# Earlier scheduling of the two weight-product matmuls (lw and pe), with new PSUM placements and the waits that go with them

A Trainium2 kernel in raw Bass, reviewed for correctness before it was run.

## The reference

~~~python
import numpy as np
import jax
import jax.numpy as jnp
def _softmax(x, axis=-1):
    return jax.nn.softmax(x, axis=axis)
def _gelu(x):
    return jax.nn.gelu(x, approximate=True)
def _silu(x):
    return jax.nn.silu(x)
def _sigmoid(x):
    return jax.nn.sigmoid(x)
def _layernorm(x, axis=-1, eps=1e-05):
    m = jnp.mean(x, axis=axis, keepdims=True)
    v = jnp.var(x, axis=axis, keepdims=True)
    return (x - m) / jnp.sqrt(v + eps)
def _scatter_add(tgt, idx, src, axis=0):
    return tgt.at[idx].add(src)
def _segment_sum(src, seg, n):
    return jax.ops.segment_sum(src, seg, n)
kernel_name = 'mk_vit_tower_d1_tok_img1024_r4_d2c3ae'
def setup_inputs(seed: int=0):
    np.random.seed(seed)
    _w = jnp.asarray
    def _rec_inputs():
        import jax
        import jax.numpy as jnp
        _rk = jax.random.key(seed)
        x = -0.000222058 + 0.999998 * jax.random.normal(jax.random.fold_in(_rk, 1), (16, 3, 96, 96), jnp.float32)
        return x
    x = _rec_inputs()
    def _L0_tok_setup():
        import jax, jax.numpy as jnp
        import numpy as np
        P = 16
        C = 3
        D = 256
        def _patchify(x, p):
            B, Cc, H, W = x.shape
            gh, gw = (H // p, W // p)
            x = x.reshape(B, Cc, gh, p, gw, p)
            x = x.transpose(0, 2, 4, 1, 3, 5)
            return x.reshape(B, gh * gw, Cc * p * p)
        key = jax.random.key(seed)
        k1, k2, k3, k4, k5 = jax.random.split(key, 5)
        patch_dim = C * P * P
        s1 = 1.0 / np.sqrt(patch_dim)
        s2 = 1.0 / np.sqrt(D)
        return {'x': jax.random.normal(k1, (32, C, 128, 128), dtype=jnp.float32), 'W1': jax.random.uniform(k2, (patch_dim, D), jnp.float32, -s1, s1), 'b1': jax.random.uniform(k3, (D,), jnp.float32, -s1, s1), 'W2': jax.random.uniform(k4, (D, D), jnp.float32, -s2, s2), 'b2': jax.random.uniform(k5, (D,), jnp.float32, -s2, s2)}
    _L0_tok_all = _L0_tok_setup()
    _L0_tok_in = {k: v for k, v in _L0_tok_all.items() if k in ('W1', 'b1', 'W2', 'b2')}
    del _L0_tok_all
    def _L0_attn_setup():
        import jax, jax.numpy as jnp
        import numpy as np
        import math
        B, S, D = (4, 512, 256)
        H, DEG, DH, BUS, SLOTS = (8, 4, 32, 128, 64)
        EPS = 1.1920929e-07
        def _rms(x, w):
            return x * jax.lax.rsqrt(jnp.mean(x * x, axis=-1, keepdims=True) + EPS) * w
        key = jax.random.key(seed)
        ks = jax.random.split(key, 20)
        g = lambda k, shape, s=0.02: jax.random.normal(k, shape, jnp.float32) * s
        return {'x': jax.random.normal(ks[0], (B, S, D), jnp.float32), 'w_norm_in': jnp.ones((D,), jnp.float32), 'w_norm_out': jnp.ones((D,), jnp.float32), 'router_w1': g(ks[1], (D, D // 2)), 'router_w2': g(ks[2], (D // 2, 3)), 'router_b2': jnp.full((3,), 0.5, jnp.float32), 'ttt_w1': g(ks[3], (D, D // 4)), 'ttt_b1': jnp.zeros((D // 4,), jnp.float32), 'ttt_w2': g(ks[4], (D // 4, H * DEG)), 'ttt_b2': jnp.zeros((H * DEG,), jnp.float32), 'lambdas': jnp.array([0.9995, 0.9995, 0.997, 0.997, 0.995, 0.995, 0.97, 0.95], jnp.float32), 'slr_wq1': g(ks[5], (D, DH)), 'slr_wq2': g(ks[6], (D, DH)), 'slr_wk1': g(ks[7], (D, DH)), 'slr_wk2': g(ks[8], (D, DH)), 'slr_wv': g(ks[9], (D, DH)), 'slr_wo': g(ks[10], (DH, D)), 'slr_lam': jnp.array(0.5, jnp.float32), 'landmarks': g(ks[11], (SLOTS, D), 0.5), 'mix_w': g(ks[12], (2 * D, D)), 'bus_compress': g(ks[13], (D, BUS)), 'bus_expand': g(ks[14], (BUS, D)), 'bus_publish': g(ks[15], (BUS, BUS))}
    _L0_attn_all = _L0_attn_setup()
    _L0_attn_in = {k: v for k, v in _L0_attn_all.items() if k in ('w_norm_in', 'w_norm_out', 'router_w1', 'router_w2', 'router_b2', 'ttt_w1', 'ttt_b1', 'ttt_w2', 'ttt_b2', 'lambdas', 'slr_wq1', 'slr_wq2', 'slr_wk1', 'slr_wk2', 'slr_wv', 'slr_wo', 'slr_lam', 'landmarks', 'mix_w', 'bus_compress', 'bus_expand', 'bus_publish')}
    del _L0_attn_all
    def _L0_ffn_setup():
        import jax, jax.numpy as jnp
        import numpy as np
        import math
        BETA = 0.9
        THRESHOLD = 1.0
        NUM_STEPS = 5
        ALPHA = 2.0
        @jax.custom_vjp
        def spike_fn(u):
            return (u > 0).astype(u.dtype)
        def _spike_fwd(u):
            return (spike_fn(u), u)
        def _spike_bwd(u, g):
            s = jnp.pi / 2.0 * ALPHA * u
            return (g * (ALPHA / 2.0) / (1.0 + s * s),)
        spike_fn.defvjp(_spike_fwd, _spike_bwd)
        key = jax.random.key(seed)
        k1, k2, k3 = jax.random.split(key, 3)
        n_embd = 256
        x = jax.random.normal(k1, (4, 512, n_embd), dtype=jnp.float32)
        W_fc = jax.random.normal(k2, (4 * n_embd, n_embd), dtype=jnp.float32) / math.sqrt(n_embd)
        W_proj = jax.random.normal(k3, (n_embd, 4 * n_embd), dtype=jnp.float32) / math.sqrt(4 * n_embd)
        return {'x': x, 'W_fc': W_fc, 'W_proj': W_proj}
    _L0_ffn_all = _L0_ffn_setup()
    _L0_ffn_in = {k: v for k, v in _L0_ffn_all.items() if k in ('W_fc', 'W_proj')}
    del _L0_ffn_all
    return {'x': x, 'L0_tok_W1': _L0_tok_in['W1'], 'L0_tok_b1': _L0_tok_in['b1'], 'L0_tok_W2': _L0_tok_in['W2'], 'L0_tok_b2': _L0_tok_in['b2'], 'L0_attn_w_norm_in': _L0_attn_in['w_norm_in'], 'L0_attn_w_norm_out': _L0_attn_in['w_norm_out'], 'L0_attn_router_w1': _L0_attn_in['router_w1'], 'L0_attn_router_w2': _L0_attn_in['router_w2'], 'L0_attn_router_b2': _L0_attn_in['router_b2'], 'L0_attn_ttt_w1': _L0_attn_in['ttt_w1'], 'L0_attn_ttt_b1': _L0_attn_in['ttt_b1'], 'L0_attn_ttt_w2': _L0_attn_in['ttt_w2'], 'L0_attn_ttt_b2': _L0_attn_in['ttt_b2'], 'L0_attn_lambdas': _L0_attn_in['lambdas'], 'L0_attn_slr_wq1': _L0_attn_in['slr_wq1'], 'L0_attn_slr_wq2': _L0_attn_in['slr_wq2'], 'L0_attn_slr_wk1': _L0_attn_in['slr_wk1'], 'L0_attn_slr_wk2': _L0_attn_in['slr_wk2'], 'L0_attn_slr_wv': _L0_attn_in['slr_wv'], 'L0_attn_slr_wo': _L0_attn_in['slr_wo'], 'L0_attn_slr_lam': _L0_attn_in['slr_lam'], 'L0_attn_landmarks': _L0_attn_in['landmarks'], 'L0_attn_mix_w': _L0_attn_in['mix_w'], 'L0_attn_bus_compress': _L0_attn_in['bus_compress'], 'L0_attn_bus_expand': _L0_attn_in['bus_expand'], 'L0_attn_bus_publish': _L0_attn_in['bus_publish'], 'L0_ffn_W_fc': _L0_ffn_in['W_fc'], 'L0_ffn_W_proj': _L0_ffn_in['W_proj']}
def reference(x, L0_tok_W1, L0_tok_b1, L0_tok_W2, L0_tok_b2, L0_attn_w_norm_in, L0_attn_w_norm_out, L0_attn_router_w1, L0_attn_router_w2, L0_attn_router_b2, L0_attn_ttt_w1, L0_attn_ttt_b1, L0_attn_ttt_w2, L0_attn_ttt_b2, L0_attn_lambdas, L0_attn_slr_wq1, L0_attn_slr_wq2, L0_attn_slr_wk1, L0_attn_slr_wk2, L0_attn_slr_wv, L0_attn_slr_wo, L0_attn_slr_lam, L0_attn_landmarks, L0_attn_mix_w, L0_attn_bus_compress, L0_attn_bus_expand, L0_attn_bus_publish, L0_ffn_W_fc, L0_ffn_W_proj):
    import jax
    import jax.numpy as jnp
    def _L0_tok_ref(x, W1, b1, W2, b2):
        import jax, jax.numpy as jnp
        import numpy as np
        P = 16
        C = 3
        D = 256
        def _patchify(x, p):
            B, Cc, H, W = x.shape
            gh, gw = (H // p, W // p)
            x = x.reshape(B, Cc, gh, p, gw, p)
            x = x.transpose(0, 2, 4, 1, 3, 5)
            return x.reshape(B, gh * gw, Cc * p * p)
        patches = _patchify(x, P)
        h = jax.nn.silu(jnp.einsum('blk,kd->bld', patches, W1) + b1)
        return jnp.einsum('bld,de->ble', h, W2) + b2
    def _L0_attn_ref(x, w_norm_in, w_norm_out, router_w1, router_w2, router_b2, ttt_w1, ttt_b1, ttt_w2, ttt_b2, lambdas, slr_wq1, slr_wq2, slr_wk1, slr_wk2, slr_wv, slr_wo, slr_lam, landmarks, mix_w, bus_compress, bus_expand, bus_publish):
        import jax, jax.numpy as jnp
        import numpy as np
        import math
        B, S, D = (4, 512, 256)
        H, DEG, DH, BUS, SLOTS = (8, 4, 32, 128, 64)
        EPS = 1.1920929e-07
        def _rms(x, w):
            return x * jax.lax.rsqrt(jnp.mean(x * x, axis=-1, keepdims=True) + EPS) * w
        b, s, d = x.shape
        hd = d // H
        residual = x
        xn = _rms(x, w_norm_in)
        route_in = xn.mean(axis=1)
        logits = jax.nn.silu(route_in @ router_w1) @ router_w2 + router_b2
        probs = jax.nn.softmax(logits, axis=-1)
        p_medium, p_full = (probs[:, 1], probs[:, 2])
        ttt = (jax.nn.silu(route_in @ ttt_w1 + ttt_b1) @ ttt_w2 + ttt_b2).reshape(b, H, DEG)
        ttt_scale = 0.1 * jnp.tanh(ttt)
        xh = xn.reshape(b, s, H, hd).transpose(1, 0, 2, 3)
        lam = lambdas[None, :, None]
        def ema_step(state, xt):
            state = lam * state + (1.0 - lam) * xt
            return (state, state)
        _, ys = jax.lax.scan(ema_step, jnp.zeros((b, H, hd), x.dtype), xh)
        ssm_out = ys.transpose(1, 0, 2, 3).reshape(b, s, d)
        q1, q2 = (xn @ slr_wq1, xn @ slr_wq2)
        k1, k2 = (xn @ slr_wk1, xn @ slr_wk2)
        v = xn @ slr_wv
        sc = 1.0 / math.sqrt(DH)
        a1 = jax.nn.softmax(jnp.einsum('bqd,bkd->bqk', q1, k1) * sc, axis=-1)
        a2 = jax.nn.softmax(jnp.einsum('bqd,bkd->bqk', q2, k2) * sc, axis=-1)
        ctx = jnp.einsum('bqk,bkd->bqd', a1 - slr_lam * a2, v)
        slr_out = ctx @ slr_wo
        mixed = ssm_out + (p_medium + p_full)[:, None, None] * slr_out
        qy = xn[:, -1:, :]
        kk = jnp.broadcast_to(landmarks[None], (b, SLOTS, d))
        attn = jax.nn.softmax(jnp.einsum('bqd,bkd->bqk', qy, kk) / math.sqrt(d), axis=-1)
        arc_ctx = jnp.einsum('bqk,bkd->bqd', attn, kk)
        mixed = mixed.at[:, -1:, :].add(p_full[:, None, None] * arc_ctx)
        out = jnp.concatenate([mixed, xn], axis=-1) @ mix_w
        out = residual + _rms(out, w_norm_out)
        summary = out.mean(axis=1, keepdims=True) @ bus_compress
        published = summary @ bus_publish
        aw = jax.nn.softmax(jnp.einsum('bqd,bkd->bqk', summary, published) / math.sqrt(BUS), axis=-1)
        context = jnp.einsum('bqk,bkd->bqd', aw, published)
        out = out + 0.1 * (context @ bus_expand)
        return out
    def _L0_ffn_ref(x, W_fc, W_proj):
        import jax, jax.numpy as jnp
        import numpy as np
        import math
        BETA = 0.9
        THRESHOLD = 1.0
        NUM_STEPS = 5
        ALPHA = 2.0
        @jax.custom_vjp
        def spike_fn(u):
            return (u > 0).astype(u.dtype)
        def _spike_fwd(u):
            return (spike_fn(u), u)
        def _spike_bwd(u, g):
            s = jnp.pi / 2.0 * ALPHA * u
            return (g * (ALPHA / 2.0) / (1.0 + s * s),)
        spike_fn.defvjp(_spike_fwd, _spike_bwd)
        h = jnp.square(jax.nn.relu(jnp.einsum('bsd,fd->bsf', x, W_fc)))
        y = jnp.einsum('bsf,df->bsd', h, W_proj)
        def step(mem, _):
            reset = jax.lax.stop_gradient(spike_fn(mem - THRESHOLD))
            mem_new = BETA * mem + y - reset * THRESHOLD
            spk = spike_fn(mem_new - THRESHOLD)
            return (mem_new, spk)
        mem0 = jnp.zeros_like(y)
        _, spks = jax.lax.scan(step, mem0, None, length=NUM_STEPS)
        return jnp.sum(spks, axis=0) / NUM_STEPS
    h = _L0_tok_ref(x, L0_tok_W1, L0_tok_b1, L0_tok_W2, L0_tok_b2)
    h = h + _L0_attn_ref(_layernorm(h, axis=-1), L0_attn_w_norm_in, L0_attn_w_norm_out, L0_attn_router_w1, L0_attn_router_w2, L0_attn_router_b2, L0_attn_ttt_w1, L0_attn_ttt_b1, L0_attn_ttt_w2, L0_attn_ttt_b2, L0_attn_lambdas, L0_attn_slr_wq1, L0_attn_slr_wq2, L0_attn_slr_wk1, L0_attn_slr_wk2, L0_attn_slr_wv, L0_attn_slr_wo, L0_attn_slr_lam, L0_attn_landmarks, L0_attn_mix_w, L0_attn_bus_compress, L0_attn_bus_expand, L0_attn_bus_publish)
    h = h + _L0_ffn_ref(_layernorm(h, axis=-1), L0_ffn_W_fc, L0_ffn_W_proj)
    return h
_drawn_inputs = setup_inputs
def setup_inputs(seed=0):
    import zlib
    import numpy as np
    out = dict(_drawn_inputs(seed))
    spreads = {'L0_attn_w_norm_in': (1.0, 0.2),
     'L0_attn_w_norm_out': (1.0, 0.2),
     'L0_attn_router_b2': (0.5, 0.6),
     'L0_attn_ttt_b1': (0.0, 0.1),
     'L0_attn_ttt_b2': (0.0, 0.1)}
    factors = {'L0_attn_router_w1': 8.0,
     'L0_attn_router_w2': 8.0,
     'L0_attn_slr_wq1': 8.0,
     'L0_attn_slr_wq2': 8.0,
     'L0_attn_slr_wk1': 8.0,
     'L0_attn_slr_wk2': 8.0,
     'L0_attn_slr_wv': 8.0,
     'L0_attn_slr_wo': 8.0,
     'L0_attn_landmarks': 8.0,
     'L0_attn_bus_compress': 8.0,
     'L0_attn_bus_expand': 8.0,
     'L0_attn_bus_publish': 8.0}
    for name, (base, spread) in spreads.items():
        noise = np.random.default_rng([zlib.crc32(name.encode()), seed]).standard_normal(out[name].shape)
        drawn = base * np.exp(spread * noise) if base else spread * noise
        out[name] = jnp.asarray(drawn.astype(out[name].dtype))
    for name, factor in factors.items():
        out[name] = (out[name] * factor).astype(out[name].dtype)
    return out
~~~

## The kernel before

This version passed the check below.

Parts that the change does not touch are left out, as marked.

~~~python
from contextlib import ExitStack
import numpy as np
import concourse.bass as bass
from concourse import mybir
ALU = mybir.AluOpType
ACT = mybir.ActivationFunctionType
F32 = mybir.dt.float32
F32R = mybir.dt.float32r
AX = mybir.AxisListType
P = 128
D = 256
DF = D // P
B = 16
GRID = 6
S = GRID * GRID
T = B * S
PATCH = 16
KP = 3 * PATCH * PATCH // P
DH = 32
SLOTS = 64
BUS = 128
F = 1024
MF = F // P
PAIR = 2 * S
NPAIR = B // 2
HALF = 64
HEADS = 8
EPS_LN = 1e-5
EPS_RMS = 1.1920929e-07
BETA, THRESHOLD, NUM_STEPS = 0.9, 1.0, 5
G_IMAGES = (10, 6)
G_TILES = (3, 2)
G_FIRST = (0, G_IMAGES[0])
G_TOKENS = tuple(n * S for n in G_IMAGES)
G_AT = (0, G_TOKENS[0])
NG = len(G_IMAGES)
NB = max(G_IMAGES)
NT = sum(G_TILES)
GT = max(G_TOKENS)
TILES = [(g, G_AT[g] + j * (G_TOKENS[g] // G_TILES[g]), G_TOKENS[g] // G_TILES[g])
         for g in range(NG) for j in range(G_TILES[g])]
TILES_OF = [[t for t, tile in enumerate(TILES) if tile[0] == g] for g in range(NG)]
PAIRS_OF = [range(G_FIRST[g] // 2, (G_FIRST[g] + G_IMAGES[g]) // 2) for g in range(NG)]
NBUF = 3
FILL = (3, 1, 3, 2)
WARM = 9
WC = 512
W2_AT, B2_AT = 0, DF * D
PACK_A = B2_AT + D
VEC = 3 * DF + 3 + 1
QK_AT = 0
V_AT = QK_AT + DF * P
R1_AT = V_AT + DF * DH
LW_AT = R1_AT + DF * P
R2_AT = LW_AT + DF * (SLOTS + DH)
WO_AT = R2_AT + 3
PACK_B = WO_AT + D
BUS_AT = 2 * DF * D
PACK_C = BUS_AT + D + BUS + D
PACK_F = DF * F
PACK_P = MF * D
# ... lines 62 to 83 left out
def build(nc, v_d, pw0_d, pw1_d, a_d, b_d, c_d, f_d, p_d, out_d):
    thresholds = spike_thresholds()
    ctx = ExitStack()
    with ctx:
        def sb(name, shape, dtype=F32):
            return ctx.enter_context(nc.sbuf_tensor(name, shape, dtype))
        def sem(name):
            return ctx.enter_context(nc.semaphore(name))
        W0 = D + G_TOKENS[0]
        PW = KP * (D + T)
# ... lines 94 to 117 left out
        rw1 = wb[:, R1_AT:LW_AT].rearrange("p (k n) -> p k n", k=DF)
        lmwo = wb[:, LW_AT:R2_AT].rearrange("p (k n) -> p k n", k=DF)
        rw2 = wb[:, R2_AT:WO_AT]
        w_out = wb[:, WO_AT:PACK_B]
        mix = wc[:, 0:BUS_AT].rearrange("p (k n) -> p k n", k=2 * DF)
        compress_t = wc[:, BUS_AT:BUS_AT + D]
        publish_t = wc[:, BUS_AT + D:BUS_AT + D + BUS]
        expand = wc[:, BUS_AT + D + BUS:PACK_C]
        ident = sb("ident", [P, P])
        image_sum = sb("image_sum", [P, NT, B])
# ... lines 128 to 148 left out
        out2 = sb("out2", [P, NT, D])
        lmwo_mix = sb("lmwo_mix", [SLOTS + DH, D])
        pub_exp = sb("pub_exp", [BUS, D])
        bus_w = sb("bus_w", [P, DF, D])
        Q_AT = [G_AT[g] + g * (HALF - S) for g in range(NG)]
        qs = sb("qs", [2 * DH, T + NG * (HALF - S)])
        ks = sb("ks", [2 * DH, T])
        vs = sb("vs", [PAIR, NPAIR, DH])
        route = sb("route", [P, DF, B])
        rhid, rexp, rden, rrec = (sb(n, [P, B]) for n in ("rhid", "rexp", "rden", "rrec"))
# ... lines 159 to 170 left out
        ssum = sb("ssum", [P, 2, NPAIR])
        srec = sb("srec", [P, 2, NPAIR])
        sfac = sb("sfac", [P, NPAIR])
        sp = sb("sp", [P, 2, NPAIR, S])
        probs = sb("probs", [P, NPAIR, PAIR])
        probs_t = sb("probs_t", [PAIR, NPAIR, PAIR])
        arc_m = sb("arc_m", [NB, NG])
        arc_b = sb("arc_b", [NB, NG])
        arc_e = sb("arc_e", [NB, NG, SLOTS])
        arc_s = sb("arc_s", [NB, NG])
        arc_r = sb("arc_r", [NB, NG])
        arc_p = sb("arc_p", [NB, NG, SLOTS])
        comb = sb("comb", [SLOTS + DH, T])
        ssm = sb("ssm", [P, DF, T])
        sqj = sb("sqj", [P, D])
        ssq = sb("ssq", [P, NT])
        rve = sb("rve", [P, NT])
        rr = sb("rr", [P, NT])
        rms = sb("rms", [P, NT, D])
        h1p = sb("h1p", [P, NT, D])
        mean = sb("mean", [P, NG, DF, NB])
        row = sb("row", [NB, NG, D])
        h1 = h1p
        stats2 = sb("stats2", [P, NT, 6])
        mv2 = sb("mv2", [P, NT, 2])
        ve2 = sb("ve2", [P, NT])
        rs2 = sb("rs2", [P, NT])
        yhat = rms
        f_hi, f_lo = sb("f_hi", [P, DF, T], F32R), sb("f_lo", [P, DF, T], F32R)
        relu = sb("relu", [P, NBUF, GT])
        square = sb("square", [P, NBUF, GT])
        count, result = xhat, a
        bank = [ctx.enter_context(nc.psum_tensor(f"bank{i}", [P, 512], F32)) for i in range(8)]
        def ps_z(g, m):
            return bank[2 * g + m][:, 0:G_TOKENS[g]]
        XT_BANKS = [6, 0, 4, 0, 0]
        H_BANKS = [4, 5, 4, 2, 3]
        def ps_h(t):
            return bank[H_BANKS[t]][:, 0:D]
        def ps_xt(t, f):
            if t in TILES_OF[0]:
                return bank[XT_BANKS[t] + f][:, 0:P]
            return bank[XT_BANKS[t]][:, f * P:(f + 1) * P]
        ps_qk = [bank[0][:, 0:n] for n in G_TOKENS]
        ps_v = [bank[1][0:PAIR, 0:len(js) * DH] for js in PAIRS_OF]
        ps_lw = bank[4][0:SLOTS + DH, 0:D]
        ps_pe = bank[1][:, 0:D]
        ps_bus = bank[1][:, :].rearrange("p (f n) -> p f n", f=DF)
        def ps_s(g, i):
            n = len(PAIRS_OF[g])
            return bank[6 + i][:, 0:n * S].rearrange("p (j k) -> p j k", j=n)
        def images_of(g):
            return slice(G_FIRST[g], G_FIRST[g] + G_IMAGES[g])
        def ps_hid(g):
            return bank[5][:, 0:B][:, images_of(g)]
        def ps_lg(g):
            return bank[5][:, B:4 * B].rearrange("p (j b) -> p j b", j=3)[:, :, images_of(g)]
        def ps_arc(g):
            return bank[4][0:G_IMAGES[g], 0:SLOTS]
        def ps_arct(g):
            return bank[4][0:SLOTS, SLOTS:SLOTS + G_IMAGES[g]]
        PT = [[(0, PAIRS_OF[0][0:3]), (1, PAIRS_OF[0][3:])], [(1, PAIRS_OF[1])]]
        def ps_pt(b, n):
            return bank[b][0:PAIR, 0:n * P].rearrange("p (j q) -> p j q", j=n)
        def ps_c(g):
            return bank[(7, 5)[g]][SLOTS:SLOTS + DH, 0:G_TOKENS[g]]
        O_AT = [(2, 0), (2, D), (3, 0), (6, 0), (6, D)]
        Y_PARTS = [(0, 0, D, 4), (1, 0, D, 5), (2, 0, D, 6), (3, 0, D, 7), (4, 0, D, 4)]
        X_BANKS = [2, 0, 3, 6, 7]
        YT_BANKS = [7, 4, 5, 1, 0]
        FC_BANKS = [0, 2, 3]
        def ps_o(t):
            b_, at = O_AT[t]
            return bank[b_][:, at:at + D]
        def ps_x(t):
            return bank[X_BANKS[t]][:, 0:D]
        def ps_m(g, f):
            return bank[5][:, f * NB:f * NB + G_IMAGES[g]]
        def ps_row(g):
            return bank[5][0:G_IMAGES[g], D:2 * D]
        def ps_yt(t):
            return bank[YT_BANKS[t]][:, 0:D].rearrange("p (f n) -> p f n", f=DF)
        def ps_f(i):
            return bank[FC_BANKS[i % len(FC_BANKS)]][:, 0:G_TOKENS[i // MF]]
        def ps_y(i):
            t, _, cols, b_ = Y_PARTS[i]
            return bank[b_][0:TILES[t][2], 0:cols]
        names = """v_in warm_ready out2_ready row_ready row_taken a_in b_in c_in f_in p_in const_zero const_ready pad_ready lam_ready mixs_ready
        rw2b_ready w1lo_ready pwhi_ready pwlo_ready wfhi_ready wflo_ready wphi_ready wplo_ready
        z_ready hidden_ready h_ready h0_ready stats_ready mv_ready ve_ready rs_ready nm_ready
        xhat_ready a_ready xt_ready xt_act xt_dve lw_ready pe_ready bus_ready lw_taken
        pe_taken bus_taken qk_ready q_taken k_taken v_ready v_taken route_ready r_ready
        rexp_ready rden_ready rrec_ready rhid_ready lg_ready lg_added lg_max lg_shift lg_exp lg_sum lg_gsum lg_rec gate_ready
        pfull_ready s_ready smax_ready sh_ready se_ready ssum_ready srec_ready sfac_ready neg_ready
        sp_ready probs_ready pt_ready pt_taken c_ready c_taken arc_ready arcm_ready arcb_ready
        arce_ready arcr_ready arcp_ready arct_ready arc_taken ssm_ready o_ready ssq_ready rve_ready
        rr_ready rms_ready h1p_ready m_ready mean_ready x_ready h1_ready
# ... lines 268 to 279 left out
        def _(sp_):
# ... lines 281 to 283 left out
            for h in range(2):
                sp_.dma_start(pw[:, G1 + h * n:G1 + (h + 1) * n], pw1_d[:, h * n:(h + 1) * n]).then_inc(pw1_in[h], 16)
                if h == 0:
                    sp_.dma_start(wa[:, :], a_d).then_inc(s["a_in"], 16)
            sp_.dma_start(wb[:, :], b_d).then_inc(s["b_in"], 16)
            sp_.dma_start(wc[:, :], c_d).then_inc(s["c_in"], 16)
            sp_.wait_ge(s["w1lo_ready"], KP)
            sp_.wait_ge(s["pwlo_ready"], KP + 2)
            sp_.dma_start(wf[:, :], f_d).then_inc(s["f_in"], 16)
            sp_.dma_start(wp[:, :], p_d).then_inc(s["p_in"], 16)
            for i, (t, c0, cols, _) in enumerate(Y_PARTS):
                _, t0, n = TILES[t]
                sp_.wait_ge(s["result_ready"], i + 1)
                sp_.dma_start(out_d[t0:t0 + n, c0:c0 + cols], result[0:n, t, c0:c0 + cols]).then_inc(s["out_sem"], 16)
            sp_.wait_ge(s["out_sem"], 16 * len(Y_PARTS))
        @block.gpsimd
        def _(pool):
# ... lines 301 to 335 left out
            g_.memset(probs[:, :, :], 0.0).then_inc(s["pad_ready"], 1)
            g_.memset(comb[0:SLOTS, :], 0.0).then_inc(s["pad_ready"], 1)
            for g in range(NG):
                at = Q_AT[g] + G_TOKENS[g]
# ... lines 340 to 381 left out
            for t in TILES_OF[0]:
                ln_power(t)
            pool.wait_ge(s["b_in"], 16)
            for j in range(3):
                g_.tensor_copy(rw2_b[:, j, :], rw2[:, j:j + 1].to_broadcast([P, P])).then_inc(s["rw2b_ready"], 1)
            pool.wait_ge(s["c_in"], 16)
            pool.wait_ge(s["lam_ready"], 2 * DF + 1)
            for f in range(DF):
# ... lines 390 to 424 left out
        def _(act):
            e = nc.scalar
            act.dma_start(vec[:, :], v_d).then_inc(s["v_in"], 16)
            act.wait_ge(s["warm_ready"], 2)
            e.activation(loaded[:, 0:1], loaded[:, 1:2], ACT.Silu)
            for k in range(KP):
                act.wait_ge(pw0_in[k], 16)
                e.activation(pw_hi[:, k * W0:(k + 1) * W0], pw[:, k * W0:(k + 1) * W0],
                             ACT.Copy).then_inc(s["pwhi_ready"], 1)
            n1 = K1 * G_TOKENS[1]
            for h in range(2):
                act.wait_ge(pw1_in[h], 16)
                e.activation(pw_hi[:, G1 + h * n1:G1 + (h + 1) * n1], pw[:, G1 + h * n1:G1 + (h + 1) * n1],
                             ACT.Copy).then_inc(s["pwhi_ready"], 1)
            def silu(g):
                for m in range(DF):
                    act.wait_ge(s["z_ready"], g * DF + m + 1)
                    e.activation(hidden[:, m, group_span(g)], ps_z(g, m), ACT.Silu,
                                 bias=b1[:, m:m + 1]).then_inc(s["hidden_ready"], 1)
            def normed(t):
                n = TILES[t][2]
                act.wait_ge(s["nm_ready"], t + 1)
                e.activation(xhat[0:n, t, :], h0[0:n, t, :], ACT.Identity, bias=nm[0:n, t, 1:2],
                             scale=rs[0:n, t, 1:2]).then_inc(s["xhat_ready"], 1)
# ... lines 449 to 452 left out
            def take_xt(t):
                _, t0, n = TILES[t]
                act.wait_ge(s["xt_ready"], t + 1)
                for f in range(1 if t in TILES_OF[0] else DF):
                    last = e.activation(xT[:, f, t0:t0 + n], ps_xt(t, f)[:, 0:n], ACT.Copy,
                                        scale=w_in[:, f:f + 1])
                last.then_inc(s["xt_act"], 1)
            def take_q(g):
                act.wait_ge(s["qk_ready"], g + 1)
                e.activation(qs[:, Q_AT[g]:Q_AT[g] + G_TOKENS[g]], ps_qk[g][0:2 * DH, :], ACT.Copy,
                             scale=float(DH) ** -0.5).then_inc(s["q_taken"], 1)
            def take_v(g):
                act.wait_ge(s["v_ready"], g + 1)
                j0, n = PAIRS_OF[g][0], len(PAIRS_OF[g])
                e.activation(vs[:, j0:j0 + n, :].rearrange("p j d -> p (j d)"), ps_v[g],
                             ACT.Copy).then_inc(s["v_taken"], 1)
            def router_hidden(g):
                act.wait_ge(s["r_ready"], g + 1)
                e.activation(rexp[:, images_of(g)], ps_hid(g), ACT.Exp, scale=-1.0 / S).then_inc(s["rexp_ready"], 1)
            def exps(g):
                j0, n = PAIRS_OF[g][0], len(PAIRS_OF[g])
                act.wait_ge(s["sh_ready"], g + 1)
                e.activation(se[:, :, j0:j0 + n, :], sh[:, :, j0:j0 + n, :], ACT.Exp).then_inc(s["se_ready"], 1)
            def exp_router(g):
                act.wait_ge(s["lg_shift"], g + 1)
                e.activation(lge[:, images_of(g), :], lgd[:, images_of(g), :], ACT.Exp).then_inc(s["lg_exp"], 1)
            def exp_arc(g):
                nb = G_IMAGES[g]
                act.wait_ge(s["arcb_ready"], g + 1)
                e.activation(arc_e[0:nb, g, :], ps_arc(g), ACT.Exp, bias=arc_b[0:nb, g:g + 1],
                             scale=float(D) ** -0.5, accum_out=arc_s[0:nb, g:g + 1]).then_inc(s["arce_ready"], 1)
            def take_probs(n_, g, part):
                act.wait_ge(s["pt_ready"], n_ + 1)
                b_, js = PT[g][part]
                e.activation(probs_t[:, js[0]:js[0] + len(js), :].rearrange("k j (i q) -> k j i q", i=2),
                             ps_pt(b_, len(js)).rearrange("k j (i q) -> k j i q", i=2)[:, :, :, 0:S],
                             ACT.Copy).then_inc(s["pt_taken"], 1)
            def squares(t):
                n = TILES[t][2]
                act.wait_ge(s["o_ready"], [1, 1, 2, 3, 3][t])
                if t >= 1:
                    act.wait_ge(s["ssq_ready"], t)
                e.activation(sqj[0:n, :], ps_o(t)[0:n, :], ACT.Square, scale=float(D) ** -0.5,
                             accum_out=ssq[0:n, t:t + 1]).then_inc(s["ssq_ready"], 1)
            def take_row(g):
                nb = G_IMAGES[g]
                act.wait_ge(s["row_ready"], g + 1)
                e.activation(row[0:nb, g, :], ps_row(g), ACT.Copy).then_inc(s["row_taken"], 1)
            def take_h1(t):
                n = TILES[t][2]
                act.wait_ge(s["x_ready"], t + 1)
                e.activation(h1[0:n, t, :], ps_x(t)[0:n, :], ACT.Copy).then_inc(s["h1_ready"], 1)
            def f_high(t):
                _, t0, n = TILES[t]
                act.wait_ge(s["yt_ready"], t + 1)
                e.activation(f_hi[:, :, t0:t0 + n], ps_yt(t)[:, :, 0:n], ACT.Copy).then_inc(s["fhi_ready"], 1)
            def high_part(w, hi, c, ready):
                at = slice(c * WC, (c + 1) * WC)
                e.activation(hi[:, at], w[:, at], ACT.Copy).then_inc(ready, 1)
            def relu_of(i):
                g = i // MF
                act.wait_ge(s["fc_ready"], i + 1)
                if i >= NBUF:
                    act.wait_ge(s["square_ready"], i - NBUF + 1)
                e.activation(relu[:, i % NBUF, 0:G_TOKENS[g]], ps_f(i), ACT.Relu).then_inc(s["relu_ready"], 1)
            def hid_high(i):
                g, m = divmod(i, MF)
                act.wait_ge(s["relu_ready"], i + 1)
                e.activation(hid_hi[:, m, group_span(g)], relu[:, i % NBUF, 0:G_TOKENS[g]],
                             ACT.Square).then_inc(s["hidhi_ready"], 1)
            act.wait_ge(s["v_in"], 16)
            silu(0)
            for t in TILES_OF[0]:
                normed(t)
            for t in TILES_OF[0]:
                take_xt(t)
            silu(1)
            e.activation(loaded[:, 0:1], loaded[:, 1:2], ACT.Exp)
            take_q(0)
            router_hidden(0)
            exps(0)
            normed(3)
            take_v(0)
            take_xt(3)
            act.wait_ge(s["lw_ready"], 1)
            e.activation(lmwo_mix[:, :], ps_lw, ACT.Copy).then_inc(s["lw_taken"], 1)
            normed(4)
            exp_router(0)
            exp_arc(0)
            take_xt(4)
            take_probs(0, 0, 0)
            take_probs(1, 0, 1)
            act.wait_ge(s["f_in"], 16)
            high_part(wf, wf_hi, 0, s["wfhi_ready"])
            layernorm(0)
            high_part(wf, wf_hi, 1, s["wfhi_ready"])
            router_hidden(1)
            layernorm(1)
            layernorm(2)
            squares(0)
            squares(1)
            squares(2)
            act.wait_ge(s["pe_ready"], 1)
            e.activation(pub_exp[:, :], ps_pe, ACT.Copy).then_inc(s["pe_taken"], 1)
            take_q(1)
            act.wait_ge(s["bus_ready"], 1)
            e.activation(bus_w[:, :, :], ps_bus, ACT.Copy).then_inc(s["bus_taken"], 1)
            exp_router(1)
            exp_arc(1)
            high_part(wf, wf_hi, 2, s["wfhi_ready"])
            exps(1)
            high_part(wf, wf_hi, 3, s["wfhi_ready"])
            act.wait_ge(s["p_in"], 16)
            high_part(wp, wp_hi, 0, s["wphi_ready"])
            high_part(wp, wp_hi, 1, s["wphi_ready"])
            layernorm(3)
            take_row(0)
            high_part(wp, wp_hi, 2, s["wphi_ready"])
            for t in TILES_OF[0]:
                take_h1(t)
            take_v(1)
            high_part(wp, wp_hi, 3, s["wphi_ready"])
            layernorm(4)
            f_high(0)
            f_high(1)
            f_high(2)
            take_probs(2, 1, 0)
            for i in range(MF):
                relu_of(i)
                hid_high(i)
                if i == 1:
                    squares(3)
                    squares(4)
            take_row(1)
            f_high(3)
            f_high(4)
            for i in range(MF, NG * MF):
                relu_of(i)
                hid_high(i)
        @block.tensor
        def _(pe):
            mm = nc.tensor.matmul
            def mm_split(out, left, right, start, stop):
                mm(out, left[0], right[1], start=start, stop=False)
                mm(out, left[1], right[0], start=False, stop=False)
                return mm(out, left[0], right[0], start=False, stop=stop)
            def keep_warm(b_, n):
                for _ in range(n):
                    mm(bank[b_][:, :], warm[:, 0:P], warm[:, :], start=True, stop=True)
            def tokenizer_up(g, ks):
                for k in ks:
# ... lines 604 to 616 left out
            def tokenizer_down(t):
# ... lines 618 to 621 left out
                for k in range(DF):
                    last = mm(ps_h(t)[0:n, :], hidden[:, k, t0:t0 + n], w2[:, k, :],
                              start=(k == 0), stop=(k == DF - 1))
                last.then_inc(s["h_ready"], 1)
# ... lines 626 to 629 left out
            def transpose_x(t):
                n = TILES[t][2]
                pe.wait_ge(s["xhat_ready"], t + 1)
                if t == 4:
                    pe.wait_ge(s["xt_act"], 4)
                transposes(lambda f: ps_xt(t, f), xhat[:, t, :], n).then_inc(s["xt_ready"], 1)
            def queries_keys(g):
                pe.wait_ge(s["xt_act"], TILES_OF[g][-1] + 1)
                pe.wait_ge(s["xt_dve"], G_TILES[0])
                if g >= 1:
                    pe.wait_ge(s["pt_taken"], 1)
                for k in range(DF):
                    last = mm(ps_qk[g], wqk[:, k, :], xT[:, k, group_span(g)],
                              start=(k == 0), stop=(k == DF - 1))
                last.then_inc(s["qk_ready"], 1)
            def values(g):
                if g >= 1:
                    pe.wait_ge(s["bus_taken"], 1)
                for jj, j in enumerate(PAIRS_OF[g]):
                    for k in range(DF):
                        last = mm(ps_v[g][:, jj * DH:(jj + 1) * DH], xT[:, k, j * PAIR:(j + 1) * PAIR],
                                  wv[:, k, :], start=(k == 0), stop=(k == DF - 1))
                last.then_inc(s["v_ready"], 1)
            def scores(g):
# ... lines 654 to 659 left out
                for i in range(2):
                    for b in range(G_FIRST[g], G_FIRST[g] + G_IMAGES[g]):
                        row = HALF * (b % 2)
                        last = mm(ps_s(g, i)[row:row + HALF, (b - G_FIRST[g]) // 2, :],
                                  qs[i * DH:(i + 1) * DH, q0 + b * S:q0 + b * S + HALF],
                                  ks[i * DH:(i + 1) * DH, b * S:(b + 1) * S], start=True, stop=True)
                    last.then_inc(s["s_ready"], 1)
            def router_up(g):
                pe.wait_ge(s["route_ready"], g + 1)
                for k in range(DF):
                    last = mm(ps_hid(g), rw1[:, k, :], route[:, k, images_of(g)],
                              start=(k == 0), stop=(k == DF - 1))
                last.then_inc(s["r_ready"], 1)
# ... lines 673 to 678 left out
            def arc_logits(g):
                if g >= 1:
                    pe.wait_ge(s["arc_taken"], g)
                for k in range(DF):
                    last = mm(ps_arc(g), xT[:, k, G_AT[g] + S - 1:G_AT[g] + G_TOKENS[g]:S], lmwo[:, k, 0:SLOTS],
                              start=(k == 0), stop=(k == DF - 1))
                last.then_inc(s["arc_ready"], 1)
# ... lines 686 to 689 left out
            def transpose_probs(g):
                pe.wait_ge(s["probs_ready"], 2 * (g + 1))
                pe.wait_ge(s["v_taken"], g + 1)
                for b_, js in PT[g]:
                    for jj, j in enumerate(js):
                        last = nc.tensor.transpose(ps_pt(b_, len(js))[:, jj, :], probs[:, j, :], ident[:, :])
                    last.then_inc(s["pt_ready"], 1)
            def context(g):
                pe.wait_ge(s["v_taken"], g + 1)
                if g >= 1:
                    pe.wait_ge(s["flo_ready"], 3)
                pe.wait_ge(s["pt_taken"], len(PT[0]) if g == 0 else len(PT[0]) + len(PT[1]))
                for jj, j in enumerate(PAIRS_OF[g]):
                    last = mm(ps_c(g)[:, jj * PAIR:(jj + 1) * PAIR], vs[:, j, :], probs_t[:, j, :],
                              start=True, stop=True)
                last.then_inc(s["c_ready"], 1)
            def mixer(g, part, tiles=None):
# ... lines 707 to 709 left out
                for t in tiles or TILES_OF[g]:
                    _, t0, n = TILES[t]
                    for k in range(DF):
                        left, right = (xT, mix[:, DF + k, :]) if part == 0 else (ssm, mix_ssm[:, k, :])
                        mm(ps_o(t)[0:n, :], left[:, k, t0:t0 + n], right,
                           start=(part == 0 and k == 0 and O_AT[t][1] == 0), stop=False,
                           skip_group_check=True)
            def mixer_end(g):
                pe.wait_ge(s["c_taken"], g + 1)
                pe.wait_ge(s["arc_taken"], g + 1)
                for t in TILES_OF[g]:
                    _, t0, n = TILES[t]
                    last = mm(ps_o(t)[0:n, :], comb[:, t0:t0 + n], lmwo_mix[:, :],
                              start=False, stop=True, skip_group_check=True)
                    if t + 1 == NT or O_AT[t + 1][0] != O_AT[t][0]:
                        last.then_inc(s["o_ready"], 1)
            def image_means(g, tiles=None):
                for t in tiles or TILES_OF[g]:
                    pe.wait_ge(s["out2_ready"], t + 1)
                    for f in range(DF):
                        n = TILES[t][2]
                        last = mm(ps_m(g, f), out2[0:n, t, f * P:(f + 1) * P],
                                  image_sum[0:n, t, G_FIRST[g]:G_FIRST[g] + G_IMAGES[g]],
                                  start=(t == TILES_OF[g][0] and f == 0), stop=(t == TILES_OF[g][-1]),
                                  skip_group_check=True)
                if t == TILES_OF[g][-1]:
                    last.then_inc(s["m_ready"], 1)
            def bus_rows(g):
                pe.wait_ge(s["mean_ready"], g + 1)
                pe.wait_ge(s["bus_taken"], 1)
                for k in range(DF):
                    last = mm(ps_row(g), mean[:, g, k, 0:G_IMAGES[g]], bus_w[:, k, :],
                              start=(k == 0), stop=(k == DF - 1))
                last.then_inc(s["row_ready"], 1)
            def residual(t):
                n = TILES[t][2]
                pe.wait_ge(s["h1p_ready"], max(t + 1, 2))
                mm(ps_x(t)[0:n, :], ident[0:n, 0:n], h1p[0:n, t, :], start=True, stop=False)
            def bus_spread(g):
                nb = G_IMAGES[g]
                pe.wait_ge(s["row_taken"], g + 1)
                for t in TILES_OF[g]:
                    _, t0, n = TILES[t]
                    at = t0 - G_AT[g]
                    mm(ps_x(t)[0:n, :], image_row[0:nb, at:at + n], row[0:nb, g, :],
                       start=(g > 0), stop=True).then_inc(s["x_ready"], 1)
            def transpose_y(t):
                n = TILES[t][2]
                pe.wait_ge(s["yhat_ready"], t + 1)
                transposes(lambda f: ps_yt(t)[:, f, :], yhat[:, t, :], n).then_inc(s["yt_ready"], 1)
            def mlp_up(i):
                g, m = divmod(i, MF)
                if m == 0:
                    pe.wait_ge(s["fhi_ready"], TILES_OF[g][-1] + 1)
                    pe.wait_ge(s["flo_ready"], TILES_OF[g][-1] + 1)
                if i >= len(FC_BANKS):
                    pe.wait_ge(s["relu_ready"], i - len(FC_BANKS) + 1)
                for k in range(DF):
                    at = slice(k * F + m * P, k * F + (m + 1) * P)
                    last = mm_split(ps_f(i), (wf_hi[:, at], wf_lo[:, at]),
                                    (f_hi[:, k, group_span(g)], f_lo[:, k, group_span(g)]),
                                    start=(k == 0), stop=(k == DF - 1))
                last.then_inc(s["fc_ready"], 1)
            def mlp_down(i):
                t, c0, cols, _ = Y_PARTS[i]
                g, t0, n = TILES[t]
                if i == 1:
                    pe.wait_ge(s["row_taken"], 2)
                elif i == 2:
                    pe.wait_ge(s["h1_ready"], 4)
                elif i >= 4:
                    pe.wait_ge(s["result_ready"], i - 3)
                for m in range(MF):
                    if t == TILES_OF[g][0]:
                        j = MF * g + m
                        if j % 3 == 2:
                            pe.wait_ge(s["hidlo_dve"], (j + 1) // 3)
                        else:
                            pe.wait_ge(s["hidlo_pool"], by_pool(j + 1))
                    if m * D % WC == 0 and t == 0:
                        pe.wait_ge(s["wplo_ready"], m * D // WC + 1)
                    at = slice(m * D + c0, m * D + c0 + cols)
                    last = mm_split(ps_y(i), (hid_hi[:, m, t0:t0 + n], hid_lo[:, m, t0:t0 + n]),
                                    (wp_hi[:, at], wp_lo[:, at]), start=(m == 0), stop=(m == MF - 1))
                last.then_inc(s["y_ready"], 1)
            pe.wait_ge(s["warm_ready"], 1)
            keep_warm(7, WARM)
            tokenizer_up(0, range(KP))
            tokenizer_up(1, range(2))
            pe.wait_ge(s["a_in"], 16)
            for t in TILES_OF[0]:
                tokenizer_down(t)
            tokenizer_up(1, range(2, KP - 1))
            pe.wait_ge(s["const_ready"], 9)
            transpose_x(0)
            transpose_x(1)
            tokenizer_up(1, [KP - 1])
            pe.wait_ge(s["h0_ready"], G_TILES[0])
            transpose_x(2)
            pe.wait_ge(s["b_in"], 16)
            queries_keys(0)
            tokenizer_down(3)
            router_up(0)
            pe.wait_ge(s["pad_ready"], 2 + NG)
            scores(0)
            tokenizer_down(4)
            values(0)
            router_logits(0)
            transpose_x(3)
            pe.wait_ge(s["c_in"], 16)
            for k in range(DF):
                last = mm(ps_lw, lmwo[:, k, :], mix[:, k, :], start=(k == 0), stop=(k == DF - 1))
            last.then_inc(s["lw_ready"], 1)
            pe.wait_ge(s["h0_ready"], NT)
            mixer(0, 0, [0])
            pe.wait_ge(s["lw_taken"], 1)
            arc_logits(0)
            mixer(0, 0, [1])
            transpose_x(4)
            mixer(0, 0, [2])
            pe.wait_ge(s["xt_act"], NT)
            transpose_probs(0)
            mixer(0, 1, [0])
            context(0)
            arc_transpose(0)
            mixer(0, 1, [1])
            router_up(1)
            mixer(0, 1, [2])
            mixer_end(0)
            pe.wait_ge(s["pt_taken"], len(PT[0]))
            mm(ps_pe, publish_t, expand, start=True, stop=True).then_inc(s["pe_ready"], 1)
            router_logits(1)
            queries_keys(1)
            pe.wait_ge(s["pe_taken"], 1)
            for f in range(DF):
                last = mm(ps_bus[:, f, :], compress_t[:, f * P:(f + 1) * P], pub_exp[:, :],
                          start=True, stop=True)
            last.then_inc(s["bus_ready"], 1)
            arc_logits(1)
            scores(1)
            pe.wait_ge(s["lg_added"], NG)
            image_means(0)
            residual(0)
            bus_rows(0)
            arc_transpose(1)
            pe.wait_ge(s["q_taken"], 2)
            pe.wait_ge(s["k_taken"], 2)
            residual(1)
            residual(2)
            pe.wait_ge(s["sh_ready"], 2)
            keep_warm(7, 3)
            bus_spread(0)
            values(1)
            mixer(1, 0)
            pe.wait_ge(s["arc_taken"], NG)
            for t in TILES_OF[0]:
                transpose_y(t)
            transpose_probs(1)
            mixer(1, 1)
            pe.wait_ge(s["wflo_ready"], DF * F // WC)
            for i in range(MF):
                mlp_up(i)
                if i == 0:
                    context(1)
                if i == 1:
                    mixer_end(1)
                if i == 6:
                    image_means(1)
            bus_rows(1)
            mlp_down(0)
            bus_spread(1)
            mlp_down(1)
            transpose_y(3)
            transpose_y(4)
            mlp_down(2)
            for i in range(MF, 2 * MF):
                mlp_up(i)
            mlp_down(3)
            mlp_down(4)
        @block.vector
        def _(dve):
# ... lines 891 to 924 left out
            def take_xt(t):
                _, t0, n = TILES[t]
                dve.wait_ge(s["xt_ready"], t + 1)
                v.tensor_scalar(xT[:, 1, t0:t0 + n], ps_xt(t, 1)[:, 0:n], w_in[:, 1:2], None,
                                ALU.mult).then_inc(s["xt_dve"], 1)
            def take_k(g):
                dve.wait_ge(s["qk_ready"], g + 1)
                v.tensor_copy(ks[:, group_span(g)], ps_qk[g][2 * DH:4 * DH, :]).then_inc(s["k_taken"], 1)
            def route_of(g):
                for f in range(DF):
# ... lines 935 to 938 left out
            def shift_scores(g):
                j0, n = PAIRS_OF[g][0], len(PAIRS_OF[g])
                for i in range(2):
                    dve.wait_ge(s["s_ready"], 2 * g + i + 1)
# ... lines 943 to 952 left out
            def probs_factors(g):
                j0, n = PAIRS_OF[g][0], len(PAIRS_OF[g])
                dve.wait_ge(s["se_ready"], g + 1)
                v.tensor_reduce(ssum[:, :, j0:j0 + n], se[:, :, j0:j0 + n, :], AX.X, ALU.add).then_inc(s["ssum_ready"], 1)
# ... lines 957 to 1019 left out
            def gated_arc(g):
                dve.wait_ge(s["arct_ready"], g + 1)
                dve.wait_ge(s["pfull_ready"], g + 1)
                v.tensor_tensor(comb[0:SLOTS, G_AT[g] + S - 1:G_AT[g] + G_TOKENS[g]:S], ps_arct(g),
                                p_full[0:SLOTS, images_of(g)], ALU.mult).then_inc(s["arc_taken"], 1)
            def gated_context(g):
                b0, nb = G_FIRST[g], G_IMAGES[g]
# ... lines 1027 to 1152 left out
            for t in TILES_OF[0]:
                take_xt(t)
            dve.wait_ge(s["xt_act"], G_TILES[0])
            dve.wait_ge(s["xt_dve"], G_TILES[0])
            route_of(0)
            dve.wait_ge(s["lam_ready"], 2 * DF + 1)
# ... lines 1159 to 1179 left out
            router_gates(0)
            dve.wait_ge(s["xt_act"], NT)
            route_of(1)
            arc_probs(0)
# ... lines 1184 to 1187 left out
            router_hidden(1)
            dve.wait_ge(s["b_in"], 16)
            rms_arg(0)
            rms_arg(1)
# ... lines 1192 to 1297 left out
def kernel(**inputs):
# ... lines 1299 to 1302 left out
    args = [nc.dram_tensor(n, v.shape, mybir.dt.from_np(v.dtype), kind="ExternalInput").ap()
            for n, v in arrays.items()]
    out = nc.dram_tensor("out_dram", (T, D), F32, kind="ExternalOutput").ap()
# ... lines 1306 to 1309 left out
~~~

## The change

Two products depend only on weights: landmarks and output projection times the mixer, and publish times expand. This version computes them early, while the tensor engine waits for the tokenizer's normalised tiles, and takes them off the later critical path. Their PSUM homes move to the unused upper halves of banks 7 and 6, and the scalar engine evacuates them right after the second `silu`, before the Exp table is loaded. The waits on `c_in`, `lw_taken`, `pe_taken` and `pt_taken` are moved to match the new order.

~~~diff
--- before.py
+++ after.py
@@ -212,10 +212,10 @@
                 return bank[XT_BANKS[t] + f][:, 0:P]
             return bank[XT_BANKS[t]][:, f * P:(f + 1) * P]
         ps_qk = [bank[0][:, 0:n] for n in G_TOKENS]
         ps_v = [bank[1][0:PAIR, 0:len(js) * DH] for js in PAIRS_OF]
-        ps_lw = bank[4][0:SLOTS + DH, 0:D]
-        ps_pe = bank[1][:, 0:D]
+        ps_lw = bank[7][0:SLOTS + DH, D:2 * D]
+        ps_pe = bank[6][:, D:2 * D]
         ps_bus = bank[1][:, :].rearrange("p (f n) -> p f n", f=DF)
         def ps_s(g, i):
             n = len(PAIRS_OF[g])
             return bank[6 + i][:, 0:n * S].rearrange("p (j k) -> p j k", j=n)
@@ -526,17 +526,20 @@
                 normed(t)
             for t in TILES_OF[0]:
                 take_xt(t)
             silu(1)
+            act.wait_ge(s["lw_ready"], 1)
+            act.wait_ge(s["xt_dve"], 1)
+            e.activation(lmwo_mix[:, :], ps_lw, ACT.Copy).then_inc(s["lw_taken"], 1)
+            act.wait_ge(s["pe_ready"], 1)
+            e.activation(pub_exp[:, :], ps_pe, ACT.Copy).then_inc(s["pe_taken"], 1)
             e.activation(loaded[:, 0:1], loaded[:, 1:2], ACT.Exp)
             take_q(0)
             router_hidden(0)
             exps(0)
             normed(3)
             take_v(0)
             take_xt(3)
-            act.wait_ge(s["lw_ready"], 1)
-            e.activation(lmwo_mix[:, :], ps_lw, ACT.Copy).then_inc(s["lw_taken"], 1)
             normed(4)
             exp_router(0)
             exp_arc(0)
             take_xt(4)
@@ -551,10 +554,8 @@
             layernorm(2)
             squares(0)
             squares(1)
             squares(2)
-            act.wait_ge(s["pe_ready"], 1)
-            e.activation(pub_exp[:, :], ps_pe, ACT.Copy).then_inc(s["pe_taken"], 1)
             take_q(1)
             act.wait_ge(s["bus_ready"], 1)
             e.activation(bus_w[:, :, :], ps_bus, ACT.Copy).then_inc(s["bus_taken"], 1)
             exp_router(1)
@@ -799,31 +800,34 @@
             pe.wait_ge(s["a_in"], 16)
             for t in TILES_OF[0]:
                 tokenizer_down(t)
             tokenizer_up(1, range(2, KP - 1))
+            pe.wait_ge(s["b_in"], 16)
+            pe.wait_ge(s["c_in"], 16)
+            for k in range(DF):
+                last = mm(ps_lw, lmwo[:, k, :], mix[:, k, :], start=(k == 0), stop=(k == DF - 1))
+            last.then_inc(s["lw_ready"], 1)
             pe.wait_ge(s["const_ready"], 9)
             transpose_x(0)
             transpose_x(1)
             tokenizer_up(1, [KP - 1])
             pe.wait_ge(s["h0_ready"], G_TILES[0])
             transpose_x(2)
-            pe.wait_ge(s["b_in"], 16)
+            pe.wait_ge(s["xt_act"], 1)
+            mm(ps_pe, publish_t, expand, start=True, stop=True).then_inc(s["pe_ready"], 1)
             queries_keys(0)
             tokenizer_down(3)
             router_up(0)
             pe.wait_ge(s["pad_ready"], 2 + NG)
+            pe.wait_ge(s["pe_taken"], 1)
+            pe.wait_ge(s["lw_taken"], 1)
             scores(0)
             tokenizer_down(4)
             values(0)
             router_logits(0)
             transpose_x(3)
-            pe.wait_ge(s["c_in"], 16)
-            for k in range(DF):
-                last = mm(ps_lw, lmwo[:, k, :], mix[:, k, :], start=(k == 0), stop=(k == DF - 1))
-            last.then_inc(s["lw_ready"], 1)
             pe.wait_ge(s["h0_ready"], NT)
             mixer(0, 0, [0])
-            pe.wait_ge(s["lw_taken"], 1)
             arc_logits(0)
             mixer(0, 0, [1])
             transpose_x(4)
             mixer(0, 0, [2])
@@ -835,13 +839,11 @@
             mixer(0, 1, [1])
             router_up(1)
             mixer(0, 1, [2])
             mixer_end(0)
-            pe.wait_ge(s["pt_taken"], len(PT[0]))
-            mm(ps_pe, publish_t, expand, start=True, stop=True).then_inc(s["pe_ready"], 1)
             router_logits(1)
             queries_keys(1)
-            pe.wait_ge(s["pe_taken"], 1)
+            pe.wait_ge(s["pt_taken"], len(PT[0]))
             for f in range(DF):
                 last = mm(ps_bus[:, f, :], compress_t[:, f * P:(f + 1) * P], pub_exp[:, :],
                           start=True, stop=True)
             last.then_inc(s["bus_ready"], 1)
~~~

## The check

The check is the build for the chip, then a run in the instruction-level simulator with its race detector on. The run must end, and the outputs must be finite and agree with the reference within bounds. The ways it can end:

A. it passes
B. a data race: two accesses to the same memory (SBUF, PSUM or DRAM) that nothing orders, a PSUM bank conflict among them
C. a semaphore race: a wait that different increments can meet, or an increment or clear that is not ordered with a wait and can change what the wait sees
D. deadlock or hang: instructions wait on each other for ever, whether the build finds the cycle, the simulator stops, or the run times out
E. NaN or inf turns up in an output or on the way
F. wrong values: finite, but they differ from the reference by more than the check allows
G. a read of memory that was never written or still holds another tile's data, or an access out of bounds
H. the build refuses the kernel: no space, an operand or instruction that the hardware rules do not allow, or a check of the builder such as low-precision accumulation
I. the chip stops the program with an error

## The review, before the run

The riskiest area is banks 6 and 7, which now hold weight products beside the transposes of tile 0 and ahead of the scores.

**Bank 7.**
- The tensor engine writes it in this order: `keep_warm(7, WARM)`, then `ps_lw` (partitions 0–95, columns 256–511), then `transpose_x(0)` with f=1 (columns 0–127).
- The vector engine reads the transpose in `take_xt(0)` and raises `xt_dve` to 1.
- The scalar engine reads `ps_lw` after `act.wait_ge(s["lw_ready"], 1)` and `act.wait_ge(s["xt_dve"], 1)`. Its own `take_xt(0)` has already waited for `xt_ready` 1. No tensor write and no vector read of bank 7 can overlap this read.
- The next writer is `scores(0)` with i=1, behind `pe.wait_ge(s["lw_taken"], 1)` and, through `queries_keys(0)`, `xt_dve` ≥ 3.

**Bank 6.**
- `transpose_x(0)` f=0 is read only by the scalar engine. For group-0 tiles `take_xt` handles f=0 alone, so `xt_act` ≥ 1 means that read is over.
- The `ps_pe` matmul follows `pe.wait_ge(s["xt_act"], 1)`. Its read follows `pe_ready`, and `scores(0)` i=0 follows `pe_taken`. The chain is closed.

**Written-bits.**
- `transpose_x(0)` opens a new group in bank 7 after `ps_lw` has finished with `stop` at k=1. The Trainium skill's PSUM page says a first matmul clears the bits of the bank and leaves the data.
- `values` already relies on this: several closed groups share bank 1 and are read together afterwards.
- Columns 256–511 fit the bank and miss both the 128 transpose columns and the at most 180 score columns.

**Banks given up.**
- Bank 4: `arc_logits(0)` no longer has `lw_taken` directly before it. The last earlier user is `ps_xt(2, 0)`, covered by `xt_act` ≥ 3. The older `ps_h(2)` is covered by `h0_ready`.
- Bank 1: `ps_bus` must follow the probability transposes. `pe.wait_ge(s["pt_taken"], len(PT[0]))` now stands directly before it, with count 2 from `take_probs(0, 0, 0)` and `take_probs(1, 0, 1)`. `context(0)` has already waited for the same value.

**Orderings the old, later waits gave for free.**
- The old `pe_taken` implied that `squares(0..2)` were done. `residual(0)` overwrites bank 2 and waits for `h1p_ready` ≥ 2, which is downstream of the squares. `residual(2)` waits for 3.
- `transpose_x(4)` has its own `xt_act` ≥ 4, and `transpose_probs` waits for `v_taken`.
- `arc_logits(1)` waits for `arc_taken`.

**Deadlock.**
- SP queues `wb` and `wc` before its first wait, so the earlier `c_in` wait cannot block on the tensor engine.
- The scalar engine now waits for `pe_ready` before `take_q(0)`. `pe_ready` needs `transpose_x(2)` and `xt_act` 1, both served by scalar work placed before that wait.
- `xt_dve` was already a prerequisite of `qk_ready`, hence of `take_q(0)`, so it depends on no later scalar instruction.
- `scores(0)` waits for two evacuations that precede `take_q(0)`. There is no cycle.

**Counts.** `lw_ready`, `lw_taken`, `pe_ready` and `pe_taken` each get one increment and are waited for at 1. `xt_act` and `xt_dve` each have one producing engine.

**Data.** `lmwo_mix` and `pub_exp` are allocations of their own, and their readers come after the tensor engine's two waits. `b_in` and `c_in` are waited for before `lmwo`, `mix`, `publish_t` and `expand` are read. Shapes, F32 dtype and arithmetic are unchanged.

**Least trusted place.** It is the stretch from the `ps_lw` matmul to its read, since `tokenizer_up(1, [KP - 1])` runs inside it and that body is partly hidden. A whole-bank warm-up on bank 7 there would erase `ps_lw`. It would equally have erased the tile-0 transpose in the earlier, passing version, so it can be excluded.

Chances: A 93%, B 3%, C 0.5%, D 1%, E 0.5%, F 1%, G 0.5%, H 0.4%, I 0.1%.

Forecast: A

## The result

The version passed the check.

## An earlier try

An earlier version of this change failed with a data race:

~~~text
PsumBankConflict: PSUM bank conflict (core 0): Activation READ(bank7) and the earlier DVE READ(bank7) both use PSUM bank 7, partitions 0-31, and nothing orders them: the earlier instruction is DVE instruction #25 and engine Activation is only synchronized with DVE instructions through #24. Two engines may not access one 2048-byte PSUM bank within the same 32-partition quadrant at the same time, reads included and whether or not their bytes overlap (here partitions 0-127 on DVE and 0-95 on Activation): the bank is one single-ported RAM per partition and the hardware does not arbitrate. On trn2 the NEFF runs to completion and NRT reports TRAINIUM_NC_ERROR_TYPE_PSUM_COLLISION (NRT_EXEC_COMPLETED_WITH_ERR, code 1004), a colliding read can return corrupted data and a colliding Activation or DVE write is mostly dropped; measured for every pairing of a PE write, an Activation read or write and a DVE read or write in one block, clean across quadrants and across banks. Order the two with a semaphore wait, or put them on different banks. (neuron-cc's scheduler fences such pairs, in a pass concourse does not run; Tile serializes the accesses to each PSUM bank.)
[cut]
~~~

From that version to this one:

~~~diff
--- before.py
+++ after.py
@@ -522,18 +522,19 @@
                              ACT.Square).then_inc(s["hidhi_ready"], 1)
             act.wait_ge(s["v_in"], 16)
             silu(0)
             for t in TILES_OF[0]:
                 normed(t)
             for t in TILES_OF[0]:
                 take_xt(t)
             silu(1)
             act.wait_ge(s["lw_ready"], 1)
+            act.wait_ge(s["xt_dve"], 1)
             e.activation(lmwo_mix[:, :], ps_lw, ACT.Copy).then_inc(s["lw_taken"], 1)
             act.wait_ge(s["pe_ready"], 1)
             e.activation(pub_exp[:, :], ps_pe, ACT.Copy).then_inc(s["pe_taken"], 1)
             e.activation(loaded[:, 0:1], loaded[:, 1:2], ACT.Exp)
             take_q(0)
             router_hidden(0)
             exps(0)
             normed(3)
             take_v(0)
~~~

## Which parts matter

Each of these was run through the same check:

- the change without its part at lines 530 to 538 (from `e.activation(loaded[:, 0:1], loaded[:, 1:2], ACT.Exp)`) of the kernel before: deadlocked ("DeadlockException: Deadlock detected! / simulate(): machine quiescent with 36 timeline(s) still parked — deadlock: /   core 0 I-1138: parked on SemWait { wait: SyncWait { sync_type: semaphore, id: 164, ant_name: Some("s_ready"), wait_mode: sem_ge_imm, wait_value: Some(1), wait_reg: None }, receive_overhead_ns: 7 }")
- the change without its part at lines 803 to 809 (from `pe.wait_ge(s["const_ready"], 9)`) of the kernel before: deadlocked ("DeadlockException: Deadlock detected! / simulate(): machine quiescent with 29 timeline(s) still parked — deadlock: /   core 0 I-1126: parked on SemWait { wait: SyncWait { sync_type: semaphore, id: 150, ant_name: Some("rexp_ready"), wait_mode: sem_ge_imm, wait_value: Some(1), wait_reg: None }, receive_overhead_ns: 7 }")
- the change without its part at lines 819 to 843 (from `pe.wait_ge(s["c_in"], 16)`) of the kernel before: passed the check

## Why

**Bank 7, two readers.** `ps_lw` now shares bank 7 with the f=1 transpose of tile 0, since `XT_BANKS[0] + 1` is 7. The scalar engine reads `ps_lw` on partitions 0-95. The vector engine reads the transpose on partitions 0-127 in `take_xt(0)`.

The columns differ, but two engines may not use one bank and quadrant together, reads included. `act.wait_ge(s["xt_dve"], 1)` orders the pair. The earlier try differs only by that line and failed with a bank 7 conflict between exactly such reads. Value 1 is enough, because tiles 1 and 2 of group 0 use banks 0, 1, 4 and 5.

`lw_ready` alone could not help. The tensor engine raises it before `transpose_x(0)`, so it says nothing of the vector engine's later read.

**Bank 7, tensor writes.** The `ps_lw` matmul and `transpose_x(0)` are in tensor order. The scalar engine's own `take_xt(0)` waits for `xt_ready` 1 before the evacuation, so that transpose is not in flight then.

The next writer in the code shown is `scores(0)`, behind `pe.wait_ge(s["lw_taken"], 1)`. Dropping only that wait was not run. `take_q(0)` follows both evacuations in scalar order and `scores(0)` reads `qs`, so a wait on it may cover this too; the head of `scores` is left out.

**Bank 6.** `ps_pe` is written after `pe.wait_ge(s["xt_act"], 1)`, which ends the scalar read of the f=0 transpose. Its evacuation precedes `scores(0)` through `pe_taken`. A version without the `xt_act` wait was not run.

**Scalar order against tensor order.** The tensor engine waits for `pe_taken` and `lw_taken` before `scores(0)`. On the scalar engine both evacuations stand after `silu(1)` and before `take_q(0)` and `exps(0)`.

With the part at lines 530 to 538 left out, no `pub_exp` copy remains, so nothing raises `pe_taken`. The tensor engine stops before `scores(0)`. The reported wait for `s_ready` 1 fits the vector engine's `shift_scores(0)`.

The `lmwo_mix` copy would also stand after `exps(0)`. That needs the shifted scores, so putting `pe_taken` back alone should not end the hang (not run).

**Producers.** With the part at lines 803 to 809 left out, nothing raises `lw_ready` or `pe_ready`. The scalar engine stops at `lw_ready`, ahead of `router_hidden(0)`, which raises `rexp_ready`. The reported wait for `rexp_ready` 1 agrees, though the waiter itself is in lines left out.

**The old copies.** With the part at lines 819 to 843 left out, both products are computed twice and the check still passes. The second `ps_lw` write follows `transpose_x(3)`, which needs `normed(3)`. That stands after `exps(0)`, so it comes after the scores were shifted. Removing the old copies therefore saves work and is not needed for this check to pass.

That run keeps the old `pt_taken` wait, so it does not test the moved one. By code, `context(0)` already waits for the same value.

**Numbers.** Operands and arithmetic are unchanged. `transpose_x(0)`, which writes bank 7 before the evacuation, clears written-bits, not the finished `ps_lw` data.

## On a chip

By the Trainium skill's PSUM page, the one-line omission of the earlier try could raise `PSUM_COLLISION` and corrupt reads on trn2, and the race detector covers that hazard here. The same page says that a first matmul clears bits and leaves unwritten bytes, which supports `ps_lw` surviving the transpose into bank 7. No chip run and no timing is shown, so whether the earlier `c_in` wait costs or saves time is open.

## The review in hindsight

The forecast was right. The deciding step was the bank 7 list, which put the vector engine's `take_xt(0)` beside the scalar read of `ps_lw` and closed it with `act.wait_ge(s["xt_dve"], 1)`; the earlier try confirms that this line is what separates a race from a pass. The bank 6 chain and the argument that both evacuations precede `take_q(0)` also agree with the runs.

The review gave least trust to the stretch from the `ps_lw` matmul to its read, naming a possible overwrite by hidden warm-up work, which it then excluded. The protection in that stretch that a run shows to be needed is the single `xt_dve` wait between two readers of different columns, and the review had already checked that wait.

## What to carry to other kernels

When a PSUM result moves into unused columns of a busy bank, list every engine that touches that bank and quadrant in the new time window, readers included, and find what orders each pair of accesses by different engines. A semaphore that the producer raises before both reads does not order the two reads. When an evacuation moves earlier, check that it stands in its engine's code before any instruction that depends on what the other engine does after waiting for it. When producers, evacuations and waits move together, check that each semaphore still has an increment, since moving only some of them hung here.
